# A change to a kernel

A Trainium2 kernel in raw Bass. Each change is traced through the code before it is run; then its result is given, and at the end why.

## The inputs

From the reference program:

~~~python
kernel_name = 'mk_decoder_postln_d2_seqx_r8_03e50f'
~~~

The reference program's inputs, by name, type and shape:

~~~text
x: float32 [128, 64, 128]
ctx_1024: float32 [128, 64, 128]
mask_Bx1xS2_if1: int32 [128, 1, 64]
L0_attn_Wq: float32 [128, 128]
L0_attn_Wk: float32 [128, 128]
L0_attn_Wv: float32 [256, 128]
L0_attn_Wg: float32 [256, 128]
L0_attn_Wgk1: float32 [32, 128]
L0_attn_Wgk2: float32 [128, 32]
L0_attn_bgk2: float32 [128]
L0_attn_Wout: float32 [128, 256]
L0_attn_rms_w: float32 [64]
L0_xattn_Wq: float32 [128, 128]
L0_xattn_bq: float32 [128]
L0_xattn_Wk: float32 [128, 128]
L0_xattn_bk: float32 [128]
L0_xattn_Wo: float32 [128, 128]
L0_xattn_bo: float32 [128]
L0_ffn_w_gate: float32 [512, 128]
L0_ffn_w_up: float32 [512, 128]
L0_ffn_w_down: float32 [128, 512]
L1_attn_W_attn: float32 [128, 384]
L1_attn_b_attn: float32 [384]
L1_attn_W_proj: float32 [128, 128]
L1_attn_b_proj: float32 [128]
L1_attn_temperature: float32 [1]
L1_xattn_Wq: float32 [128, 128]
L1_xattn_Wk: float32 [128, 128]
L1_xattn_Wv: float32 [128, 128]
L1_xattn_Wo: float32 [128, 128]
L1_ffn_base_w: float32 [128, 128]
L1_ffn_base_b: float32 [128]
L1_ffn_lora_A: float32 [128, 8]
L1_ffn_lora_B: float32 [8, 8, 128]
L1_ffn_router_w: float32 [8, 128]
L1_ffn_router_b: float32 [8]
~~~

## The kernel

This version passes the check below. Parts that the changes do not touch are left out, as marked.

~~~python
from contextlib import ExitStack
import numpy as np
import concourse.bass as bass
from concourse import mybir
SUBLAYERS = 6
NSEQ, SEQ, D = 128, 64, 128
P = 128
TILE = 2 * SEQ
NT = NSEQ * SEQ // TILE
G = 4
NG = NT // G
GW = G * TILE
# ... lines 13 to 18 left out
DECAYS = (2 * LEVELS - 1) * HALF
# ... lines 20 to 108 left out
        before = slotted[i - 1] if i else None
        after = slotted[i + 1] if i + 1 < len(slotted) else mix
# ... lines 111 to 127 left out
    before = slotted[-1]
# ... lines 129 to 152 left out
    def await_nth(self, eng, name, g, n, per):
        self.wait(eng, name, g * per + n)
# ... lines 155 to 223 left out
def tensor_scores(nc, S, still, spread, start=True, stop=True):
# ... lines 225 to 248 left out
def attention_over_keys(nc, sh, ac, am, prev):
    with ExitStack() as ctx:
# ... lines 251 to 255 left out
        def bank(name, n=1):
            return ctx.enter_context(nc.psum_tensor(f"keys_{name}", [P, n * 512], F32))
        wq, wk, wv, wo = ([kept(f"{n}_{kind}", [P, D]) for kind in ("causal", "masked")] for n in ("wq", "wk", "wv", "wo"))
# ... lines 259 to 272 left out
        b.xT = sb("xT", [P, 2, GW])
        kT, qT = sb("kT", [P, 2, GW]), sb("qT", [P, 2, GW])
# ... lines 275 to 286 left out
        S = bank("S", 4)
        E_, T = bank("E"), bank("T")
        OB = [bank("O0"), bank("O1")]
        c = Counts(sh, nc, "keys")
        c.new(*NORM_SEMS, "weights", "zeros", "prep", "bo", "ctx0", "ctx1", "mask0", "mask1", "xr",
              "xT_done", "xT", "k_done", "kT", "q_done", "qT", "spread", "v_done", "v", "scores", "mx", "sub", "exp",
              "pT_done", "pT", "pv", "rinv", "oT")
        loads = [(dst[:, :], x[n]) for i, x in enumerate((ac, am))
                 for dst, n in ((wq[i], "wq"), (wk[i], "wk"), (wv[i], "wv"), (wo[i], "wo"))]
# ... lines 296 to 322 left out
        def _(pool):
# ... lines 324 to 326 left out
            def early(g, p, part):
# ... lines 328 to 331 left out
                if part == (3 if causal else 1):
                    c.await_nth(pool, "kT", g, 1, 1)
                    c.free_tile(pool, "scores", g, G - 1)
                    pool_spread(nc, pool, c, spread[:, p, :, :, :, :], kT[:, p, :], heads)
# ... lines 336 to 345 left out
        def _(pe):
            def prepare(stage_, g):
                if stage_ == 0 and g == 0:
                    pe.wait_ge(c["weights"], NW)
                    pe.wait_ge(c["prep"], 2)
                    nc.tensor.matmul(OB[1][:, 2 * P:2 * P + D], bv_all[:, :], wo[0][:, :], start=True, stop=True) \
# ... lines 352 to 355 left out
            def keys(g, p):
                if g < NG:
                    c.await_nth(pe, "xT", g, 1, 1)
                    project(wk[0], b.xT[:, p, :], "k_done")
                else:
                    c.free_group(pe, "v", g, 2, turn=1)
                    pe.wait_ge(c[f"ctx{p}"], (g - NG - p) * 8 + 16)
                    project(wk[1], cT[:, p, :], "k_done")
            def turn_x(g, p):
# ... lines 365 to 369 left out
                else:
                    c.await_nth(pe, "kT", g, 1, 1)
# ... lines 372 to 376 left out
            def early(g, p, part):
# ... lines 378 to 385 left out
                if part == 4:
                    c.await_nth(pe, "kT" if causal else "xT", g, 1, 1)
                    project(wq[0 if causal else 1], b.xT[:, p, :], "q_done")
                if part == 6:
                    c.await_nth(pe, "qT", g, 1, 1)
                    src = b.xT if causal else cT
# ... lines 392 to 399 left out
            def scores(g, p, t):
# ... lines 401 to 403 left out
                if t == 0:
                    c.await_nth(pe, "spread", g, QH, QH)
                    c.await_nth(pe, "qT", g, 1, 1)
# ... lines 407 to 409 left out
                tensor_scores(nc, S, qT[:, p, t * TILE:(t + 1) * TILE], spread[:, p, t, :, :, :], stop=False)
# ... lines 411 to 423 left out
            def weigh(g, p, t):
# ... lines 425 to 430 left out
                o = OB[t % 2]
# ... lines 432 to 456 left out
            def output(g, p, t):
                c.await_tile(pe, "oT", g, t)
                nc.tensor.matmul(OB[t % 2][:, 2 * P:2 * P + D], oT[:, t % 2, :], wo[0 if g < NG else 1][:, :], start=True, stop=True) \
# ... lines 460 to 474 left out
        def _(act):
            def keys(g, p):
                c.await_nth(act, "k_done", g, 1, 1)
                c.free_group(act, "spread", g, QH)
                nc.scalar.activation(kT[:, p, :], E_[:, :], ACT.Identity, bias=bk[:, 0:1] if g < NG else 0.0) \
                    .then_inc(c["kT"], 1)
            def turned_x(g, p):
                c.await_nth(act, "xT_done", g, 1, 1)
                c.free_group(act, "v_done" if g - 2 < NG else "q_done", g, 1)
                nc.scalar.activation(b.xT[:, p, :], E_[:, :], ACT.Copy).then_inc(c["xT"], 1)
            def early(g, p, part):
# ... lines 486 to 493 left out
                if part == 4:
                    c.await_nth(act, "q_done", g, 1, 1)
                    c.free_tile(act, "scores", g, G - 1)
                    nc.scalar.activation(qT[:, p, :], E_[:, :], ACT.Identity, bias=bq[:, 0:1] if causal else 0.0,
                                         scale=qscale[0 if causal else 1][:, 0:1]).then_inc(c["qT"], 1)
                if part == 6:
                    c.await_nth(act, "v_done", g, 1, 1)
                    c.free_tile(act, "pv", g, G - 1)
                    for half in range(2):
                        rows = slice(half * SEQ, (half + 1) * SEQ)
                        nc.scalar.activation(
                            vz[rows, p, :, :, :, :].rearrange("q t s r (e c) -> q (t s r) e c", c=48)
                            [:, :, :, HD * half:HD * half + HD],
                            E_[rows, :].rearrange("q (a e c) -> q a e c", e=2, c=HD), ACT.Copy).then_inc(c["v"], 1)
            def take(g, p, t, half):
# ... lines 509 to 511 left out
                nc.scalar.activation(pT[:, t % 2, 4 * half:4 * half + 4, :].rearrange("q n k -> q (n k)"), T[:, :],
                                     ACT.Copy).then_inc(c["pT"], 1)
# ... lines 514 to 530 left out
        def _(dve):
            def prepare(stage_, g):
# ... lines 533 to 540 left out
                if stage_ == 0 and g == 0:
                    dve.wait_ge(c["bo"], 1)
                    nc.vector.tensor_tensor(bo[:, :], bo[:, :], OB[1][:, 2 * P:2 * P + D], ALU.add).then_inc(c["bo"], 1)
# ... lines 544 to 555 left out
            def weighted(g, p, t):
                o = OB[t % 2]
# ... lines 558 to 563 left out
            def slot(g, p, t):
# ... lines 565 to 568 left out
                if n := back(g, p, t, 3, 2 * NG):
# ... lines 570 to 572 left out
                    vector_residual(nc, dve, sh, b, c, gg, p2, tt, OB[tt % 2][:, 2 * P:2 * P + D])
            return Part(lambda g, p, part: None, (lambda g, p, t: None, slot), 3, groups=2 * NG, prepare=prepare)
        return stage
def attention_over_queries(nc, sh, a, prev):
    with ExitStack() as ctx:
# ... lines 578 to 582 left out
        def bank(name, n=1):
            return ctx.enter_context(nc.psum_tensor(f"cross_{name}", [P, n * 512], F32))
        wq, wk, wo = (kept(n, [P, D]) for n in ("wq", "wk", "wo"))
# ... lines 586 to 599 left out
        b.xT = sb("xT", [P, 2, GW])
        kT, qT = sb("kT", [P, 2, GW]), sb("qT", [P, 2, GW])
        vtok = sb("vtok", [P, 2, G, D])
        spread[0] = sb("spread0", [P, G, 2, QH, SEQ])
        S = bank("S", 4)
        E_ = bank("E")
        OB = bank("O", 2)
        OUT = bank("OUT")
        c = Counts(sh, nc, "cross")
        c.new(*NORM_SEMS, "weights", "zeros", "prep", "ctx0", "ctx1", "xr", "xT_done", "xT", "k_done", "kT",
              "q_done", "qT", "spread", "v_done", "v", "scores", "mx", "sub", "exp", "paired", "sums", "rinv", "vz",
              "pv", "oT")
        loads = [(wq[:, :], a["wq"]), (wk[:, :], a["wk"]), (wo[:, :], a["wo"]),
# ... lines 613 to 621 left out
        def _(sp):
            for g in range(NG):
                c.free_group(sp, "k_done", g, 1)
                sp.dma_start(cT[:, g % 2, :], a["ctx_T"][:, bass.ds(g * GW, GW)]).then_inc(c[f"ctx{g % 2}"], 16)
        @stage.on("gpsimd")
        def _(pool):
            def early(g, p, part):
                if g == 0 and part == 0:
                    pool.wait_ge(c["weights"], NW)
                if part == 2:
                    c.await_nth(pool, "qT", g, 1, 1)
                    c.free_tile(pool, "scores", g, G - 1)
                    pool_spread(nc, pool, c, spread[p][:, :, :, :, :], qT[:, p, :], heads)
# ... lines 635 to 668 left out
        def _(pe):
            def project(w, src, name):
                nc.tensor.matmul(E_[:, :], w[:, :], src, start=True, stop=True).then_inc(c[name], 1)
            def early(g, p, part):
# ... lines 673 to 683 left out
                if part == 1:
                    c.await_nth(pe, "xT", g, 1, 1)
                    project(wq, b.xT[:, p, :], "q_done")
                if part == 3:
                    c.await_nth(pe, "qT", g, 1, 1)
                    pe.wait_ge(c[f"ctx{p}"], (g - p) * 8 + 16)
                    project(wk, cT[:, p, :], "k_done")
                if part == 5:
                    c.await_nth(pe, "kT", g, 1, 1)
                    for t in range(G):
                        last = nc.tensor.transpose(E_[:, t * TILE:(t + 1) * TILE], kT[:, p, t * TILE:(t + 1) * TILE],
                                                   sh.ident[:, :])
                    last.then_inc(c["v_done"], 1)
            def scores(g, p, t):
                if g == 0 and t == 0:
                    prev.c.freed(pe, 0, 1, 2, 3)
                if t == 0:
                    c.await_nth(pe, "spread", g, QH, QH)
                    c.await_nth(pe, "kT", g, 1, 1)
                c.free_last(pe, "sub", g, t, 1)
                tensor_scores(nc, S, kT[:, p, t * TILE:(t + 1) * TILE], spread[p][:, t, :, :, :]) \
                    .then_inc(c["scores"], 1)
            def weigh(g, p, t):
# ... lines 707 to 710 left out
                for j in range(QH):
                    for s in range(2):
                        rows = slice(s * SEQ, (s + 1) * SEQ)
                        for r in range(4):
                            last = nc.tensor.matmul(OB[32 * r:32 * r + 32, s * 512:s * 512 + SEQ],
# ... lines 716 to 719 left out
            def output(g, p, t):
# ... lines 721 to 724 left out
                nc.tensor.matmul(OUT[:, t * D:(t + 1) * D], oT[:, t % 2, :, :].rearrange("q s k -> q (s k)"), wo[:, :],
# ... lines 726 to 736 left out
        def _(act):
            def early(g, p, part):
                if g == 0 and part == 0:
                    act.wait_ge(c["prep"], PREP)
                if part == 0:
                    c.await_nth(act, "xT_done", g, 1, 1)
                    c.free_group(act, "q_done", g, 1)
                    nc.scalar.activation(b.xT[:, p, :], E_[:, :], ACT.Copy).then_inc(c["xT"], 1)
                if part == 1:
                    c.await_nth(act, "q_done", g, 1, 1)
                    c.free_group(act, "spread", g, QH)
                    nc.scalar.activation(qT[:, p, :], E_[:, :], ACT.Identity, bias=bq[:, 0:1], scale=qscale[:, 0:1]) \
                        .then_inc(c["qT"], 1)
                if part == 3:
                    c.await_nth(act, "k_done", g, 1, 1)
                    c.free_tile(act, "scores", g, G - 1)
                    c.free_group(act, "v_done", g, 1)
                    nc.scalar.activation(kT[:, p, :], E_[:, :], ACT.Identity, bias=bk[:, 0:1]).then_inc(c["kT"], 1)
                if part == 5:
                    c.await_nth(act, "v_done", g, 1, 1)
                    c.free_tile(act, "vz", g, G - 1)
                    nc.scalar.activation(vtok[:, p, :, :].rearrange("q t d -> q (t d)"), E_[:, :], ACT.Copy) \
                        .then_inc(c["v"], 1)
            def first(g, p, t):
                if n := back(g, p, t, 3):
# ... lines 762 to 764 left out
                    nc.scalar.activation(oT[:, tt % 2, :, :],
                                         OB[:, :].rearrange("q (s n) -> q s n", n=512)[:, :, 0:SEQ], ACT.Copy) \
# ... lines 767 to 778 left out
        def _(dve):
# ... lines 780 to 793 left out
            def slot(g, p, t):
                if n := back(g, p, t, 0):
                    vector_softmax_in(nc, dve, c, S, mx, pe_in, n[0], n[2])
                if n := back(g, p, t, 3):
# ... lines 798 to 800 left out
                    vector_residual(nc, dve, sh, b, c, gg, p2, tt, OUT[:, tt * D:(tt + 1) * D])
# ... lines 802 to 807 left out
def gated_linear_attention(nc, sh, a):
    with ExitStack() as ctx:
# ... lines 810 to 812 left out
        def bank(name, n=1):
            return ctx.enter_context(nc.psum_tensor(f"gla_{name}", [P, n * 512], F32))
        VW = GH * GDV
        wq, wk = sb("wq", [P, D]), sb("wk", [P, D])
# ... lines 817 to 822 left out
        b.xT = sb("xT", [P, 2, GW])
        qu = sb("qu", [P, 2, 2 * G, SEQ + HALF])
        kT = sb("kT", [P, 2, GW])
# ... lines 826 to 828 left out
        ex = sb("ex", [P, 2 * G, DECAYS])
# ... lines 830 to 851 left out
        EA, EB = E2[:, 0:512], E2[:, 512:1024]
        OB, OUT = bank("OB"), bank("OUT")
        gram_blocks = GP[:, :].rearrange("q (b w) -> q b w", w=256)
        c = Counts(sh, nc, "gla")
        c.new("weights", "zeros", "split", "scaled", "wz_done", "wz",
              "xT_done", "xT", "z_done", "za", "ze", "zl", "g", "q_done", "qT", "k_done", "kT",
              "vg_done", "vg", "gate", "ex_done", "ex", "up", "fine", "low", "gram", "cross", "at", "o_done", "o",
# ... lines 859 to 862 left out
        loads = [(wg1[:, :], a["Wgk1"]), (wg2[:, :], a["Wgk2_T"]),
                 (b3[:, :], a["bgk2"].rearrange("(a n) -> a n", a=1).to_broadcast([3, D])),
                 (wq[:, :], a["Wq_T"]), (wk[:, :], a["Wk_T"]), (wvg[:, 0:VW], a["Wv_T"]), (wvg[:, VW:], a["Wg_T"]),
# ... lines 866 to 886 left out
        def await_pair(eng, name, g, i, n, per):
            eng.wait_ge(c[name], g * 2 * per + i * per + n)
        stage = Stage(sh, c, loads)
        c.last = {**{n: ("at", 2 * NG * AT) for n in range(GH)}, 4: ("ex", NG * G), 5: ("yT", 2 * NG),
# ... lines 891 to 893 left out
        def _(pool):
# ... lines 895 to 901 left out
            def keys_and_fine(g, p, i):
                c.await_nth(pool, "ex", g, 2 * i + 2, G)
                c.await_nth(pool, "kT", g, 1, 1)
                free_pair(pool, "gram", g, i, 1, 1)
                seqs = slice(4 * i, 4 * i + 4)
                for level in range(LEVELS - 1):
                    nc.gpsimd.tensor_tensor(
                        halves(low[:, level, i * 256:(i + 1) * 256].rearrange("q (s k) -> q s k", k=SEQ), level, False),
                        nodes(ex[:, seqs, level * SEQ + HALF:(level + 1) * SEQ], level),
                        halves(kT[:, p, i * 256:(i + 1) * 256].rearrange("q (s k) -> q s k", k=SEQ), level, False),
                        ALU.mult).then_inc(c["low"], 1)
                level = LEVELS - 2
                nc.gpsimd.tensor_tensor(nodes(up[:, level, seqs, :], level),
                                        nodes(ex[:, seqs, level * SEQ:level * SEQ + HALF], level),
                                        halves(qu[:, p, seqs, 0:SEQ], level, True), ALU.mult).then_inc(c["fine"], 1)
                free_pair(pool, "gram", g, i, 1, 2)
                nc.gpsimd.tensor_tensor(qu[:, p, seqs, SEQ:],
                                        ex[:, seqs, DECAYS - HALF:],
                                        qu[:, p, seqs, 1:SEQ:2], ALU.mult).then_inc(c["fine"], 1)
            def squares(g, p, i):
                await_pair(pool, "o", g, i, 1, 1)
                free_pair(pool, "ss", g, i, 1, 1)
                nc.gpsimd.tensor_tensor(sq[:, i, :, :], o[:, p, 2 * i:2 * i + 2, :], o[:, p, 2 * i:2 * i + 2, :], ALU.mult) \
                    .then_inc(c["sq"], 1)
            def gated(g, p, i):
                await_pair(pool, "y", g, i, 1, 1)
                c.await_nth(pool, "gate", g, 1, 1)
                free_pair(pool, "yT_done", g, i, 1, 1)
                nc.gpsimd.tensor_tensor(yg[:, i, :, :], y[:, i, :, :], gate[:, p, 2 * i:2 * i + 2, :], ALU.mult) \
                    .then_inc(c["yg"], 1)
            def norm_scales(g, p):
                c.await_nth(pool, "moments", g, G, G)
                c.free_group(pool, "norm", g, G)
                nc.gpsimd.tensor_scalar(b.ve[:, p, :], b.mv[:, p, :, 1], 1.0, LN_EPS, ALU.mult, ALU.add) \
                    .then_inc(c["rstd"], 1)
                c.await_nth(pool, "rstd", g, 1, 4)
                nc.gpsimd.tensor_tensor(b.rstd[:, p, :], b.ve[:, p, :], sh.neg_half[:, :], ALU.pow) \
                    .then_inc(c["rstd"], 1)
                c.await_nth(pool, "rstd", g, 2, 4)
                nc.gpsimd.tensor_tensor(b.shift[:, p, :], b.mv[:, p, :, 0], b.rstd[:, p, :], ALU.mult) \
                    .then_inc(c["rstd"], 1)
                c.await_nth(pool, "rstd", g, 3, 4)
                nc.gpsimd.tensor_scalar(b.nshift[:, p, :], b.shift[:, p, :], -1.0, 1.0, ALU.mult, ALU.mult) \
                    .then_inc(c["rstd"], 1)
            def body(g, p, ahead):
                n, l, k = live(g + 1), live(g - 1), live(g - 2)
                if l:
                    gated(g - 1, 1 - p, 0)
                if live(g):
                    keys_and_fine(g, p, 1)
                if l:
                    gated(g - 1, 1 - p, 1)
                if k:
                    norm_scales(g - 2, p)
                ahead(0)
                ahead(1)
                if live(g):
                    squares(g, p, 0)
                ahead(2)
                if live(g):
                    squares(g, p, 1)
                ahead(3)
                if n:
                    keys_and_fine(g + 1, 1 - p, 0)
            def drain(n):
                if n == 0:
                    norm_scales(NG - 2, 0)
                if n == 1:
                    gated(NG - 1, 1, 0)
                    gated(NG - 1, 1, 1)
                if n == 3:
                    norm_scales(NG - 1, 1)
            return Part(body=body, drain=drain)
        @stage.on("tensor")
        def _(pe):
            pe.wait_ge(c["weights"], NW)
            pe.wait_ge(sh.consts, 16)
            nc.tensor.matmul(EA[:, 0:D], wg1[:, :], wg2[:, :], start=True, stop=True).then_inc(c["wz_done"], 1)
            pe.wait_ge(c["zeros"], ZEROS)
            pe.wait_ge(c["split"], 9)
            pe.wait_ge(c["scaled"], 2)
            pe.wait_ge(c["wz"], 1)
            def turn_x(g, p):
                sh.arrived(pe, g)
                if g >= 1:
                    c.await_nth(pe, "ex", g - 1, G, G)
                for t in range(G):
                    last = nc.tensor.transpose(EA[:, t * TILE:(t + 1) * TILE],
                                               tokens(sh, g, t, 1), sh.ident[:, :])
                last.then_inc(c["xT_done"], 1)
            def gate_logits(g, p):
                c.await_nth(pe, "xT", g, 1, 1)
                nc.tensor.matmul(EA[:, :], ones[:, :], bias[:, :, :].rearrange("q t n -> q (t n)"), start=True, stop=False)
                for t in range(G):
                    last = nc.tensor.matmul(EA[:, t * D:(t + 1) * D], b.xT[:, p, t * TILE:(t + 1) * TILE], wz[:, :],
                                            start=False, stop=t == G - 1)
                last.then_inc(c["z_done"], 1)
            def queries(g, p):
                c.await_nth(pe, "xT", g, 1, 1)
# ... lines 1001 to 1008 stand in the diff
            def decay_sums(g, p, t):
                for s_ in range(2):
                    rows = slice(s_ * SEQ, (s_ + 1) * SEQ)
                    last = nc.tensor.matmul((EA, EB)[s_][:, 0:DECAYS], g_[rows, p, t * D:(t + 1) * D],
                                            decay[rows, :], start=True, stop=True)
                last.then_inc(c["ex_done"], 1)
            def gram(g, p, i):
                free_back(pe, "at", g, i, AT, 1)
                for level in range(LEVELS):
                    if level < LEVELS - 2:
                        await_pair(pe, "up", g, i, level + 1, UP)
                    else:
                        await_pair(pe, "fine", g, i, level - (LEVELS - 2) + 1, FINE)
                    if level < LEVELS - 1:
                        await_pair(pe, "low", g, i, level + 1, LOW)
                    for t in range(2):
                        for s_ in range(2):
                            for h in range(GH):
                                rows = slice(h * GDK, (h + 1) * GDK)
                                key = slice((2 * i + t) * TILE + s_ * SEQ, (2 * i + t) * TILE + (s_ + 1) * SEQ)
                                seq, col = 2 * (2 * i + t) + s_, h * 512 + t * 256 + level * HALF
                                if level < LEVELS - 1:
                                    last = nc.tensor.matmul(GP[s_ * SEQ:(s_ + 1) * SEQ, col:col + HALF],
                                                            low[rows, level, key], up[rows, level, seq, :],
                                                            start=True, stop=True)
                                else:
                                    last = nc.tensor.matmul(GP[s_ * SEQ:(s_ + 1) * SEQ, col:col + SEQ + HALF],
                                                            kT[rows, p, key], qu[rows, p, seq, :],
                                                            start=True, stop=True)
                last.then_inc(c["gram"], 1)
            def mix(g, p, i):
                await_pair(pe, "at", g, i, AT, AT)
                free_back(pe, "o", g, i, 1, 1)
                for t in range(2):
                    for h in range(GH):
                        for s_ in range(2):
                            rows = slice(s_ * SEQ, (s_ + 1) * SEQ)
                            last = nc.tensor.matmul(OB[rows, t * VW + h * GDV:t * VW + (h + 1) * GDV],
                                                    at[rows, i, h, t, :], vg[rows, p, 2 * i + t, h * GDV:(h + 1) * GDV],
                                                    start=True, stop=True)
                last.then_inc(c["o_done"], 1)
            def turn(g, i, bank_):
                await_pair(pe, "yg", g, i, 1, 1)
                for t in range(2):
                    for f in range(2):
                        last = nc.tensor.transpose(bank_[:, t * VW + f * P:t * VW + (f + 1) * P],
                                                   yg[:, i, t, f * P:(f + 1) * P], sh.ident[:, :])
                last.then_inc(c["yT_done"], 1)
            def output(g, i):
                await_pair(pe, "yT", g, i, 1, 1)
                free_back(pe, "h", g, i, 1, 1)
                for t in range(2):
                    for f in range(2):
                        last = nc.tensor.matmul(OUT[:, t * D:(t + 1) * D], yT[:, i, t, f * P:(f + 1) * P],
                                                wout[:, f, :], start=f == 0, stop=f == 1)
                last.then_inc(c["out_done"], 1)
            def body(g, p, ahead):
                m, n, l, k = live(g), live(g + 1), live(g - 1), live(g - 2)
                if m:
                    gram(g, p, 0)
                    c.await_nth(pe, "vg", g, G, G)
                    c.await_nth(pe, "ex", g, 2, G)
                    decay_sums(g, p, 2)
                if k:
                    output(g - 2, 0)
                if m:
                    c.await_nth(pe, "ex", g, 3, G)
                    decay_sums(g, p, 3)
                if k:
                    output(g - 2, 1)
                if n:
                    turn_x(g + 1, 1 - p)
                if l:
                    if m:
                        c.await_nth(pe, "ex", g, G, G)
                    turn(g - 1, 0, EB)
                ahead(0)
                if n:
                    gate_logits(g + 1, 1 - p)
                if m:
                    mix(g, p, 0)
                ahead(1)
                if n:
                    if l:
                        await_pair(pe, "yT", g - 1, 0, 1, 1)
                    queries(g + 1, 1 - p)
                    keys(g + 1, 1 - p)
                if m:
                    gram(g, p, 1)
                ahead(2)
                if n:
# ... lines 1100 to 1106 stand in the diff
                    if not n:
                        await_pair(pe, "yT", g - 1, 0, 1, 1)
# ... lines 1109 to 1116 stand in the diff
                        await_pair(pe, "yT", g - 1, 1, 1, 1)
                    decay_sums(g + 1, 1 - p, 0)
                if m:
                    if n:
                        c.await_nth(pe, "vg", g + 1, 3, G)
                    mix(g, p, 1)
# ... lines 1123 to 1130 stand in the diff
                    output(NG - 2, 1)
                if n == 1:
                    await_pair(pe, "yT", NG - 2, 1, 1, 1)
                    turn(NG - 1, 0, EB)
                    await_pair(pe, "o", NG - 1, 1, 1, 1)
                    turn(NG - 1, 1, OB)
                if n == 2:
                    output(NG - 1, 0)
                    output(NG - 1, 1)
            return Part(body=body, drain=drain)
        @stage.on("scalar")
        def _(act):
            nc.scalar.preload_act_table_set("natural_log_exp_and_others")
            act.wait_ge(c["wz_done"], 1)
            nc.scalar.activation(wz[:, :], EA[:, 0:D], ACT.Copy).then_inc(c["wz"], 1)
            act.wait_ge(c["zeros"], ZEROS)
            def inputs(g, p):
                c.await_nth(act, "xT_done", g, 1, 1)
                c.free_group(act, "vg_done", g, G)
                nc.scalar.activation(b.xT[:, p, :], EA[:, :], ACT.Copy).then_inc(c["xT"], 1)
            def softplus(g):
                c.await_nth(act, "z_done", g, 1, 1)
                c.free_group(act, "g", g, 1, turn=1)
                nc.scalar.activation(za[:, :], EA[:, :], ACT.Abs).then_inc(c["za"], 1)
                c.await_nth(act, "za", g, 1, 1)
                nc.scalar.activation(ze[:, :], za[:, :], ACT.Exp, scale=-1.0).then_inc(c["ze"], 1)
                c.await_nth(act, "ze", g, 1, 1)
                nc.scalar.activation(zl[:, :], ze[:, :], ACT.Ln, bias=1.0).then_inc(c["zl"], 1)
            def queries(g, p):
                c.await_nth(act, "q_done", g, 1, 1)
                c.free_group(act, "gram", g, 2)
                nc.scalar.activation(qu[:, p, :, 0:SEQ], EB[:, :].rearrange("q (s k) -> q s k", k=SEQ), ACT.Copy) \
# ... lines 1163 to 1169 stand in the diff
                    c.free_group(act, "o_done", g, 2)
                c.await_nth(act, "vg_done", g, t + 1, G)
                nc.scalar.activation(vg[:, p, t, :], bank_[:, :], ACT.Copy).then_inc(c["vg"], 1)
            def gates(g, p):
                c.await_nth(act, "vg", g, G, G)
                c.free_group(act, "yg", g, 2)
                nc.scalar.activation(gate[:, p, :, :], vg[:, p, :, VW:], ACT.Silu).then_inc(c["gate"], 1)
                nc.scalar.preload_act_table_set("natural_log_exp_and_others")
            def decays(g, t):
                c.await_nth(act, "ex_done", g, t + 1, G)
                if t % 2 == 0:
                    free_pair(act, "up", g, t // 2, UP, 1)
                    free_pair(act, "low", g, t // 2, LOW, 1)
                    free_pair(act, "fine", g, t // 2, FINE, 1)
                nc.scalar.activation(ex[:, 2 * t:2 * t + 2, :],
                                     E2[:, :].rearrange("q (s n) -> q s n", n=512)[:, :, 0:DECAYS], ACT.Exp) \
                    .then_inc(c["ex"], 1)
            def cross(g, i):
                await_pair(act, "gram", g, i, 1, 1)
                free_back(act, "o_done", g, i, 1, 2)
                for s_ in range(2):
                    rows = slice(s_ * SEQ, s_ * SEQ + HALF)
                    last = nc.scalar.activation(at[rows, i, :, :, HALF:].rearrange("q h t k -> q (h t) k"),
                                                gram_blocks[rows, :, 0:HALF], ACT.Copy)
                last.then_inc(c["cross"], 1)
            def outputs(g, p, i):
                await_pair(act, "o_done", g, i, 1, 1)
                if i == 0:
                    c.free_group(act, "y", g, 2)
                nc.scalar.activation(o[:, p, 2 * i:2 * i + 2, :], OB[:, :].rearrange("q (t n) -> q t n", n=VW), ACT.Copy) \
                    .then_inc(c["o"], 1)
            def inverse_roots(g):
                c.await_nth(act, "r", g, 1, R)
                nc.scalar.activation(lns[:, :], sse[:, :], ACT.Ln).then_inc(c["r_ln"], 1)
                c.await_nth(act, "r_ln", g, 1, 1)
                nc.scalar.activation(r0[:, :], lns[:, :], ACT.Exp, scale=-0.5).then_inc(c["r_exp"], 1)
            def turned(g, i, bank_):
                await_pair(act, "yT_done", g, i, 1, 1)
                free_pair(act, "out_done", g, i, 1, 1)
                nc.scalar.activation(yT[:, i, :, :], bank_[:, :].rearrange("q (t n) -> q t n", n=VW), ACT.Copy) \
                    .then_inc(c["yT"], 1)
            def normalise(g, p, t):
                c.await_nth(act, "rstd", g, 4, 4)
                nc.scalar.activation(tokens(sh, g, t, 1), b.h[:, p, t, :], ACT.Identity,
                                     bias=b.nshift[:, p, t:t + 1], scale=b.rstd[:, p, t:t + 1]).then_inc(c["norm"], 1)
            def body(g, p, ahead):
                m, n, l, k = live(g), live(g + 1), live(g - 1), live(g - 2)
                if l:
                    inverse_roots(g - 1)
                if m:
                    cross(g, 0)
                    decays(g, 2)
                    decays(g, 3)
                if n:
                    inputs(g + 1, 1 - p)
                if l:
                    turned(g - 1, 0, EB)
                ahead(0)
                if n:
                    softplus(g + 1)
                if m:
                    outputs(g, p, 0)
                ahead(1)
                if n:
                    queries(g + 1, 1 - p)
                if m:
                    gates(g, p)
                if n:
                    keys(g + 1, 1 - p)
                if m:
                    cross(g, 1)
                ahead(2)
                if n:
                    values_and_gates(g + 1, 1 - p, 0, EA)
                    values_and_gates(g + 1, 1 - p, 1, EB)
                if l:
                    turned(g - 1, 1, EA if n else EB)
                ahead(3)
                if n:
                    values_and_gates(g + 1, 1 - p, 2, OB)
                if k:
                    normalise(g - 2, p, 0)
                if n:
                    decays(g + 1, 0)
                if k:
                    normalise(g - 2, p, 1)
                    normalise(g - 2, p, 2)
                if m:
# ... lines 1258 to 1264 stand in the diff
                if n == 0:
                    inverse_roots(NG - 1)
                if n == 1:
                    turned(NG - 1, 0, EB)
                    turned(NG - 1, 1, OB)
                if n == 2:
                    for t in range(G):
                        normalise(NG - 2, 0, t)
                if n == 4:
                    for t in range(G):
                        normalise(NG - 1, 1, t)
            return Part(body=body, drain=drain)
        @stage.on("vector")
        def _(dve):
            dve.wait_ge(c["weights"], NW)
            dve.wait_ge(sh.consts, 16)
            nc.vector.tensor_copy(cut0[:, :], b3[:, :]).then_inc(c["split"], 1)
            nc.vector.tensor_scalar(wq[:, :], wq[:, :], float(GDK) ** -0.5, None, ALU.mult).then_inc(c["scaled"], 1)
            dve.wait_ge(c["split"], 1)
            nc.vector.tensor_tensor(rest1[:, :], b3[:, :], cut0[:, :], ALU.subtract).then_inc(c["split"], 1)
            nc.vector.tensor_scalar(wout[:, :, :], wout[:, :, :], rms[:, 0:1], None, ALU.mult).then_inc(c["scaled"], 1)
            dve.wait_ge(c["split"], 2)
            nc.vector.tensor_copy(cut1[:, :], rest1[:, :]).then_inc(c["split"], 1)
            dve.wait_ge(c["split"], 3)
            nc.vector.tensor_tensor(rest2[:, :], rest1[:, :], cut1[:, :], ALU.subtract).then_inc(c["split"], 1)
            dve.wait_ge(c["split"], 4)
            nc.vector.tensor_copy(cut2[:, :], rest2[:, :]).then_inc(c["split"], 1)
            nc.vector.tensor_scalar(part[:, :], cut0[:, :], sh.ident[0:3, 0:1], None, ALU.mult).then_inc(c["split"], 1)
            dve.wait_ge(c["split"], 6)
            nc.vector.scalar_tensor_tensor(rest1[:, :], cut1[:, :], sh.ident[0:3, 1:2], part[:, :], ALU.mult, ALU.add) \
                .then_inc(c["split"], 1)
            dve.wait_ge(c["split"], 7)
            nc.vector.scalar_tensor_tensor(b3[:, :], cut2[:, :], sh.ident[0:3, 2:3], rest1[:, :], ALU.mult, ALU.add) \
                .then_inc(c["split"], 1)
            dve.wait_ge(c["split"], 8)
            nc.vector.tensor_copy(bias[:, :, :], b3[:, :].unsqueeze(1).to_broadcast([3, G, D])).then_inc(c["split"], 1)
            dve.wait_ge(c["zeros"], ZEROS)
            def log_decay(g, p):
                c.await_nth(dve, "zl", g, 1, 1)
                c.free_group(dve, "ex_done", g, G)
                nc.vector.scalar_tensor_tensor(g_[:, p, :], EA[:, :], 0.0, zl[:, :], ALU.min, ALU.subtract) \
                    .then_inc(c["g"], 1)
            def upper(g, p, i):
                c.await_nth(dve, "ex", g, 2 * i + 2, G)
                c.await_nth(dve, "qT", g, 1, 1)
                free_pair(dve, "gram", g, i, 1, 1)
                seqs = slice(4 * i, 4 * i + 4)
                for level in range(LEVELS - 2):
                    nc.vector.tensor_tensor(nodes(up[:, level, seqs, :], level),
                                            nodes(ex[:, seqs, level * SEQ:level * SEQ + HALF], level),
                                            halves(qu[:, p, seqs, 0:SEQ], level, True), ALU.mult).then_inc(c["up"], 1)
            def place(g, p, i):
                await_pair(dve, "cross", g, i, 1, 1)
                blocks = at[:, i, :, :, :].rearrange("q h t k -> q (h t) k")
                n = 0
                for level in range(1, LEVELS - 1):
                    m, pieces = span(level)
                    if level > 1:
                        await_pair(dve, "at", g, i, n, AT)
                    nc.vector.copy_predicated(
                        halves(blocks, level, True),
                        node[:, (level - 1) * HALF:level * HALF].rearrange("q (n m) -> q n m", m=m).unsqueeze(1)
                        .to_broadcast([P, 2 * GH, pieces, m]),
                        nodes(gram_blocks[:, :, level * HALF:(level + 1) * HALF], level)).then_inc(c["at"], 1)
                    n += 1
                base = (LEVELS - 2) * HALF
                await_pair(dve, "at", g, i, n, AT)
                nc.vector.copy_predicated(blocks, node[:, base:base + SEQ].unsqueeze(1).to_broadcast([P, 2 * GH, SEQ]),
                                          gram_blocks[:, :, (LEVELS - 1) * HALF:(LEVELS - 1) * HALF + SEQ]) \
                    .then_inc(c["at"], 1)
                await_pair(dve, "at", g, i, n + 1, AT)
                nc.vector.copy_predicated(blocks[:, :, 1:SEQ:2],
                                          node[:, base + SEQ:].unsqueeze(1).to_broadcast([P, 2 * GH, HALF]),
                                          gram_blocks[:, :, (LEVELS - 1) * HALF + SEQ:]).then_inc(c["at"], 1)
            def sum_squares(g, p, i):
                await_pair(dve, "sq", g, i, 1, 1)
                nc.vector.tensor_reduce(ss[:, p, i * 2 * GH:(i + 1) * 2 * GH],
                                        sq[:, i, :, :].rearrange("q t (h e) -> q (t h) e", h=GH), X, ALU.add) \
                    .then_inc(c["ss"], 1)
            def mean_square(g, p):
# ... lines 1345 to 1365 left out
            def residual(g, p, i):
                if i == 0:
                    c.free_group(dve, "norm", g, G)
                await_pair(dve, "out_done", g, i, 1, 1)
                nc.vector.tensor_tensor(b.h[:, p, 2 * i:2 * i + 2, :], OUT[:, 0:2 * D].rearrange("q (t d) -> q t d", d=D),
                                        tokens(sh, g, 2 * i, 2).rearrange("q (t d) -> q t d", d=D), ALU.add) \
                    .then_inc(c["h"], 1)
                await_pair(dve, "h", g, i, 1, 1)
# ... lines 1374 to 1421 left out
def quantised_ffn(nc, sh, a, prev):
    with ExitStack() as ctx:
# ... lines 1424 to 1428 left out
        def bank(name, dt=F32):
# ... lines 1430 to 1456 left out
        OUT = [bank("OUT0"), bank("OUT1")]
        WS = OUT[1]
# ... lines 1459 to 1525 left out
        def _(pe):
# ... lines 1527 to 1545 left out
            def slot(g, p, t):
# ... lines 1547 to 1565 left out
                if n := back(g, p, t, 2):
# ... lines 1567 to 1569 left out
                    for n_ in range(NCH):
                        last = nc.tensor.matmul(OUT[tt % 2][:, tt * D:(tt + 1) * D], hqT[:, tt % 2, n_ * P:(n_ + 1) * P],
# ... lines 1572 to 1611 left out
        def _(dve):
# ... lines 1613 to 1670 left out
            def residual(g, p, t):
# ... lines 1672 to 1675 left out
                nc.vector.scalar_tensor_tensor(b.h[:, p, t, :], OUT[t % 2][:, t * D:(t + 1) * D],
# ... lines 1677 to 1708 left out
def lora_mixture(nc, sh, a, prev):
    with ExitStack() as ctx:
# ... lines 1711 to 1715 left out
        def bank(name, n=1):
# ... lines 1717 to 1719 left out
        xT = sb("xT", [P, 4, GW])
# ... lines 1721 to 1737 left out
        OUT = [OUT0, bank("OUT1", 2)]
        c = Counts(sh, nc, "mix")
        c.new("weights", "zeros", "split", "scaled")
        c.adopt(sh.counts[0], {
            "xT_done": ("xT_done", NG), "xT": ("xT", NG), "small": ("z_done", NG), "mx": ("za", NG), "lg": ("ze", NG),
            "ee": ("zl", NG), "route": ("g", NG), "outer": ("q_done", NG), "outerT_done": ("qT", NG),
            "outerT": ("k_done", NG), "out_done": ("kT", NG), "h": ("gate", NG), "stats": ("vg", NT),
            "moments": ("ex", NT), "rstd": ("o", 2 * NG), "norm": ("h", 2 * NG)})
# ... lines 1746 to 1781 left out
        def _(pe):
# ... lines 1783 to 1788 left out
            def turn_x(g):
                prev.normed(pe, NG + g)
                free(pe, "xT", g, 1, 1)
# ... lines 1792 to 1794 left out
            def routes(g):
                c.await_nth(pe, "xT", g, 1, 1)
# ... lines 1797 to 1801 left out
                for t in range(G):
                    last = nc.tensor.matmul(SM[g % 2][:, t * W:(t + 1) * W], xT[:, g % 4, t * TILE:(t + 1) * TILE],
# ... lines 1804 to 1815 left out
            def outputs(g, p):
# ... lines 1817 to 1819 left out
                out = OUT[g % 2]
# ... lines 1821 to 1823 left out
                for t in range(G):
                    at = t % 2 * 512 + t // 2 * D
                    nc.tensor.matmul(out[:, at:at + D], xT[:, g % 4, t * TILE:(t + 1) * TILE], weights[:, :],
# ... lines 1827 to 1844 left out
        def _(act):
            def inputs(g):
                c.await_nth(act, "xT_done", g, 1, 1)
                free(act, "out_done", g, 1, 4)
                nc.scalar.activation(xT[:, g % 4, :], XT[:, :], ACT.Copy).then_inc(c["xT"], 1)
# ... lines 1850 to 1852 left out
            def turned(g, p):
                c.await_nth(act, "outerT_done", g, 1, 1)
                free(act, "out_done", g, 1, 2)
                nc.scalar.activation(outerT[:, p, :, :].rearrange("q i n -> q (i n)"), OT[:, 0:2 * TILE], ACT.Copy) \
# ... lines 1857 to 1873 left out
        def _(dve):
# ... lines 1875 to 1920 left out
            def residual(g, p):
                c.await_nth(dve, "out_done", g, 1, 1)
                free(dve, "norm", g, G, 2)
                nc.vector.tensor_tensor(b.h[:, p, :, :].rearrange("q (b a) d -> q a b d", a=2),
                                        OUT[p][:, :].rearrange("q (a n) -> q a n", n=512)[:, :, 0:2 * D]
# ... lines 1926 to 1947 left out
def decoder(nc, d, out):
    sh = Shared()
    sh.dram, sh.counts = d, []
    with ExitStack() as ctx:
# ... lines 1952 to 1969 left out
        cross = attention_over_queries(nc, sh, dict(
            wq=d["L0_xattn_Wq"], wk=d["L0_xattn_Wk"], wo=d["L0_xattn_Wo"],
            bq=d["L0_xattn_bq"], bk=d["L0_xattn_bk"], bo=d["L0_xattn_bo"], ctx_T=d["ctx_T"]), gla)
        ffn = quantised_ffn(nc, sh, of("L0_ffn_"), cross)
        sh.context_read = lambda eng: eng.wait_ge(cross.c["k_done"], NG)
        keys = attention_over_keys(nc, sh, dict(
            wq=w[:, 0:D], wk=w[:, D:2 * D], wv=d["L1_attn_Wv_parity"], wo=d["L1_attn_W_proj"],
            bq=bias[0:D], bk=bias[D:2 * D], bv=bias[2 * D:3 * D], bo=d["L1_attn_b_proj"],
            temperature=d["L1_attn_temperature"]), dict(
            wq=d["L1_xattn_Wq_T"], wk=d["L1_xattn_Wk_T"], wv=d["L1_xattn_Wv_parity"], wo=d["L1_xattn_Wo_T"],
# ... lines 1980 to 2051 left out
~~~

## The check

Each version is built for the chip and then run in the instruction-level simulator with its race detector on. The run must end, and the outputs must be finite and agree with the reference within bounds. A version can fail by a data race, a semaphore race, a deadlock, NaN or inf, wrong values, a read of memory that it has not written, or a refusal by the build. The simulator fills memory that was never written with NaN and refuses most reads of bytes that still belong to an earlier tile.

## Change 1, to the kernel above

~~~diff
--- before.py
+++ after.py
@@ -1001,8 +1001,9 @@
                 free_pair(pe, "yT", g, 0, 1, 2)
                 nc.tensor.matmul(EB[:, :], wq[:, :], b.xT[:, p, :], start=True, stop=True).then_inc(c["q_done"], 1)
             def keys(g, p):
-                c.await_nth(pe, "qT", g, 1, 1)
-                nc.tensor.matmul(EB[:, :], wk[:, :], b.xT[:, p, :], start=True, stop=True).then_inc(c["k_done"], 1)
+                if g >= 1:
+                    await_pair(pe, "o", g - 1, 0, 1, 1)
+                nc.tensor.matmul(OB[:, :], wk[:, :], b.xT[:, p, :], start=True, stop=True).then_inc(c["k_done"], 1)
             def values_and_gates(g, p, t, bank_):
                 nc.tensor.matmul(bank_[:, :], b.xT[:, p, t * TILE:(t + 1) * TILE], wvg[:, :],
                                  start=True, stop=True).then_inc(c["vg_done"], 1)
@@ -1100,7 +1101,7 @@
                     c.await_nth(pe, "g", g + 1, 1, 1)
                     c.await_nth(pe, "za", g + 1, 1, 1)
                     values_and_gates(g + 1, 1 - p, 0, EA)
-                    c.await_nth(pe, "kT", g + 1, 1, 1)
+                    c.await_nth(pe, "qT", g + 1, 1, 1)
                     values_and_gates(g + 1, 1 - p, 1, EB)
                     c.await_nth(pe, "vg", g + 1, 1, G)
                 if l:
@@ -1109,8 +1110,7 @@
                     turn(g - 1, 1, EA if n else EB)
                 ahead(3)
                 if n:
-                    if m:
-                        await_pair(pe, "o", g, 0, 1, 1)
+                    c.await_nth(pe, "kT", g + 1, 1, 1)
                     values_and_gates(g + 1, 1 - p, 2, OB)
                     c.await_nth(pe, "vg", g + 1, 2, G)
                     if l:
@@ -1123,8 +1123,9 @@
                 if n:
                     c.await_nth(pe, "ex", g + 1, 1, G)
                     decay_sums(g + 1, 1 - p, 1)
-                    c.await_nth(pe, "ex", g + 1, 2, G)
-                    values_and_gates(g + 1, 1 - p, 3, EA)
+                    if k:
+                        await_pair(pe, "h", g - 2, 1, 1, 1)
+                    values_and_gates(g + 1, 1 - p, 3, OUT)
             def drain(n):
                 if n == 0:
                     output(NG - 2, 0)
@@ -1163,7 +1164,7 @@
                     .then_inc(c["qT"], 1)
             def keys(g, p):
                 c.await_nth(act, "k_done", g, 1, 1)
-                nc.scalar.activation(kT[:, p, :], EB[:, :], ACT.Copy).then_inc(c["kT"], 1)
+                nc.scalar.activation(kT[:, p, :], OB[:, :], ACT.Copy).then_inc(c["kT"], 1)
             def values_and_gates(g, p, t, bank_):
                 if t == 0:
                     c.free_group(act, "gate", g, 1)
@@ -1258,7 +1259,7 @@
                     outputs(g, p, 1)
                 if n:
                     decays(g + 1, 1)
-                    values_and_gates(g + 1, 1 - p, 3, EA)
+                    values_and_gates(g + 1, 1 - p, 3, OUT)
                 if k:
                     normalise(g - 2, p, 3)
             def drain(n):
~~~

### Trace

1. The diff, hunk by hunk.
   - PE `keys`: the K projection moves from EB to OB. The `qT` wait goes, and for g >= 1 a wait on `o` of pair (g-1, 0) arrives.
   - PE body: the wait before `values_and_gates(g + 1, 1 - p, 1, EB)` changes from `kT` to `qT`.
   - PE body: before the slice-2 matmul into OB, the conditional wait on `o` becomes an unconditional `kT` wait.
   - PE body: slice 3 goes to OUT instead of EA. It is guarded by `h` of (g-2, 1) if k, and the wait for `ex` 2 goes.
   - ACT `keys` reads OB.
   - ACT body reads slice 3 from OUT.

2. Does keys(g+1) on OB meet mix(g, 0)? In body(g), PE issues `mix(g, p, 0)` into OB, then `queries`, then keys(g+1). The new wait is `await_pair(pe, "o", g, 0, 1, 1)`, that is o >= 2g+1. ACT increments `o` on the activation that reads all of OB.
   - Body(5): o >= 11, exactly the eleventh `outputs`, pair (5, 0).
   - The trip that makes group 0: no wait, and no earlier printed writer of OB; the prologue uses EA only. Group 1, in body(0): o >= 1.
   - Hence neither the write nor a bank collision with the ACT read is unordered.

3. Can that wait hang? ACT reaches `outputs(g, p, 0)` after `softplus(g + 1)`, which needs z_done(g+1), and then needs o_done(g, 0). PE issues both `gate_logits` and `mix(g, p, 0)` before keys. ACT's own `keys` comes after `outputs`, so the order is acyclic.

4. The next OB writers. Slice 2 of group g+1 waits `c.await_nth(pe, "kT", g + 1, 1, 1)`, so ACT's read of K from OB is finished. The removed `o` wait on (g, 0) has already been passed in keys(g+1), earlier on the same queue. After it, `mix(g, p, 1)` waits for `vg` of g+1 to reach 3, the ACT read of slice 2. The later mix(g+1, 0) follows `o` of (g, 1) through `free_back`. For the first group, body(0) has waited for vg(0, G) before mix(0, 0). OB closes on every trip.

5. EB without the K projection. `queries` writes EB after `yT` of (g-1, 0) when l holds. The next EB writer is slice 1, now behind `qT` of g+1, the increment on ACT's read of EB. Then `decay_sums(g + 1, 1 - p, 0)` writes EB behind `vg` reaching 2, the read of slice 1. Nothing between `queries` and slice 1 writes EB in the printed body: `gram` writes GP and `keys` writes OB.

6. Does anybody lose an order that came from the removed `qT` wait? Pool `keys_and_fine` reads `qu[:, p, seqs, 0:SEQ]` but waits only for `ex`, `kT` and `gram`. Before the change, k_done was issued after qT, so kT implied qT. Now k_done can come before qT. ACT issues qT's activation before kT's.
   - The other wait is `c.await_nth(pool, "ex", g, 2 * i + 2, G)`, at least ex 2 of that group.
   - ex comes from ex_done of `decay_sums`, issued by PE after its `qT` wait before slice 1.
   - So qT, the PE wait, decay_sums, ex, Pool is still a chain of semaphores for i = 0 and i = 1.
   - PE `gram` reads `qu` and `kT` after `fine`, which lies behind the same Pool waits. DVE `upper` waits for `qT` directly.
   
   The suspicion does not hold.

7. `b.xT` for the K matmul: `queries` waits for xT(g+1) just ahead on the same queue. ACT's overwrite waits for all of `vg_done` two groups back, and slice 3 is still the last reader. The Trainium skill's TensorE page states that matmuls complete in program order, so that count covers the K and Q reads too. kT's slot reuse still follows the `gram` wait in ACT `queries`.

8. OUT before slice 3. Earlier in body(g), `output(g - 2, 1)` writes OUT[:, 0:256]; DVE `residual` reads it and increments `h`. The new wait is h >= 2(g-2)+2.
   - g = 2: h >= 2, both halves of group 0. g = 5: h >= 8.
   - For g = -1, 0 and 1, k is false and no output has written OUT. Slice 3 of the preceding group could still be there, but body(g) waits at its top for `vg` of g to reach G, which is ACT's read of it.
   
   OUT therefore has no live reader when slice 3 lands.

9. OUT after slice 3. The next `output(g - 1, 0)` is in body(g+1), behind `c.await_nth(pe, "vg", g, G, G)` under m. The last slice 3 is for group NG-1 in body(NG-2); body(NG-1) has m true and waits the same. Drain outputs follow later on the queue. The output matmuls use start on f == 0, so the older bits of slice 3 are cleared.

10. Could the `h` wait hang? ACT runs `normalise(g - 2, p, 0)` before `decays(g + 1, 0)`; it needs rstd(g-2), hence the moments of all tiles and both residuals. PE already waits for ex(g+1) to reach 1 before `decay_sums(g + 1, 1 - p, 1)`, just ahead of the new wait. So h(g-2, 1) has necessarily arrived, whatever the unprinted DVE body order is. The wait adds no new dependency.

11. EA without slice 3. After `decay_sums(g + 1, 1 - p, 1)`, the next EA and EB writer is decay_sums of t = 2 in the next body. It has its own `c.await_nth(pe, "ex", g, 2, G)`, so the removed ex wait is replaced there. ACT issues decays(g+1, 1) and then slice 3, matching PE's order. `vg` counts still go 1 to 4 in order.

12. Legality: OUT and OB come from `bank("OB"), bank("OUT")`, each one 512-column fp32 bank. Slice 3 is 2*VW = 512 wide, as it was in EA, and K is GW = 512 wide. ACT may read PSUM. Hand-off of banks through `c.last`: the printed entry for bank 4 is ("ex", NG*G), and the final EA use is the ex of the last group. The final OB and OUT uses are still in the drain, untouched. Some `c.last` lines are left out.

13. The riskiest new accesses are slice 3 into OUT, closed by `await_pair(pe, "h", g - 2, 1, 1, 1)` and by the vg wait at the top of the next body, and Pool's read of `qu`, closed through ex. No cycle, uncovered write or arithmetic change appears, so the forecast is that the version passes.

Verdict before the run: it passes the check (chance of passing: 90 in 100).

### Result

The version failed with a data race.

~~~text
PsumBankConflict: PSUM bank conflict (core 0): PE WRITE(ffn_OUT1) and the earlier Activation READ(gla_OUT) both use PSUM bank 7, partitions 0-31, and nothing orders them: the earlier instruction is Activation instruction #13 and engine PE is only synchronized with Activation instructions through #12.
Prior Instruction I-21399 : ACT Activation wait:S[gla_vg_done]>=4 out=[dt.float32@gla_vg_set+1536:[[4096, 128], [1, 512]]] in=[dt.float32@gla_OUT_set:[[512, 128], [1, 512]], 0, 1, 0] func=ActivationFunctionType.Copy  update:S[gla_vg]++1
Current Instruction I-3593 :  PE Matmult wait:S[ffn_wabs]>=3 out=[dt.float32@ffn_OUT1_set:[[512, 128], [1, 3]]] in=[dt.float32@ffn_wabs_set:[[3, 128], [1, 3]], dt.float32@ffn_ones_set:[[128, 128], [1, 128]]] start_tensor_calc=True stop_tensor_calc=True tile_size=(128, 128) tile_position=(0, 0)  update:S[ffn_wsum]++1
~~~

## Trying a fix

The PE write to `ffn_OUT1`, behind `ffn_wabs` at 3, meets ACT instruction #13, the read of `gla_OUT` behind `gla_vg_done` at 4: slice 3 of group 0. PE is synchronized with ACT only through #12, by count `decays(0, 1)`. The change's `values_and_gates(g + 1, 1 - p, 3, OUT)` in body(-1) set it off. FFN has `WS = OUT[1]`, likely used by weight preparation between bodies -1 and 0. The wait for `vg` of group 0 comes later, after `gram` in body(0); formerly OUT was untouched until body(2). `OB[1]` in the keys preparation is likely exposed too. PE must see slice 3 read before leaving the body. A wait there protects every bank 7 borrower; guarding FFN alone would miss the keys matmul.

~~~diff
--- before.py
+++ after.py
@@ -1127,4 +1127,5 @@
                         await_pair(pe, "h", g - 2, 1, 1, 1)
                     values_and_gates(g + 1, 1 - p, 3, OUT)
+                    c.await_nth(pe, "vg", g + 1, G, G)
             def drain(n):
                 if n == 0:
~~~

For group 0 the wait is `vg` at least 4, exactly the increment on ACT #13, so the FFN matmul follows the read. ACT needs only `decays(g + 1, 1)` and earlier work before it, whose matmuls PE has issued, so no cycle appears. The main risk is the other direction: group 1's slice 3 in body(0) may meet a preparation result not yet read. The wait for `g` of group 1 likely orders DVE's preparation reads before it. Chance of passing: 77 in 100.

The patched version passed the check.

The run confirms that waiting for slice 3's read clears the conflict; the patched version was not run on a chip. Preparation "between bodies -1 and 0", and its use of `WS`, were guesses at left-out lines. "protects every bank 7 borrower" goes too far: the wait does not order a borrower's read before a later slice 3. It stands on every trip, probably more than needed, and gives up overlapping the read with the next body's `gram`.

## Why change 1 failed

A bank belongs to every stage that allocates it, so a read of it must be ordered before the next write by any stage. Before the change, slice 3 used EA, and gla's first write of OUT was `output(g - 2, 0)` in body(2). The opening trips left bank 7 free for preparation.

A chip can be harmed. The code lacks the order, and the Trainium skill's PSUM page says that a TensorE write meeting a ScalarE read in one bank and quadrant raises `PSUM_COLLISION` with bad data. An early write would also replace three columns of the slice.

The trace in hindsight. Step 9 went wrong: it takes gla's `output(g - 1, 0)` as the next write of OUT after slice 3, while the FFN's matmul writes the same bank sooner. Its `vg` wait protects gla's own later outputs, not a foreign write queued before it. Step 8 rests on the same assumption: "OUT therefore has no live reader when slice 3 lands" was checked against gla's accesses alone, and the message does not decide it. Step 12 considered sharing only at the end, through `c.last`, and no step visited `WS = OUT[1]`.

The printed code showed early guests. In attention_over_keys, `prepare` under `if stage_ == 0 and g == 0` makes PE write `OB[1][:, 2 * P:2 * P + D]`, and DVE reads it. Its banks are S 4, E, T, O0, O1, so O1 is likely bank 7. In gla, gram's columns `h * 512` and `c.last`'s `range(GH)` followed by 4 and 5 suggest GP on 0 to 3 and E2 on 4 and 5; OB and OUT are then 6 and 7. The keys preparation is thus a possible second conflict. The message does not name it, and its place in the queues is not printed.

The patched version still lets group 1's slice 3 use the bank in body(0). The run reports no conflict there, but the order of that write after the preparation reads rests on left-out lines.

Step 13's pass falls with step 9. Steps 2 to 7, 10 and 11 hold on recount.

To carry over. When a change makes new use of a PSUM bank, or uses it at another time, list every tensor of other stages on that physical bank and check the order of their accesses against it, preparation code in the opening trips included, not just the hand-over at the end.
